# A change to a kernel

A Trainium2 kernel in Tile for eight cores. Each change is traced through the code before it is run; then its result is given, and at the end why.

## The inputs

From the reference program:

~~~python
kernel_name = 'mk_adj_preln_d1_adj_r2_53883b'
_drawn_inputs = setup_float32
def setup_float32(seed: int=0):
    np.random.seed(seed)
    _w = jnp.asarray
    def _rec_inputs():
        import jax
        import jax.numpy as jnp
        _gk = jax.random.key(0)
        x = 8.953e-05 + 1 * jax.random.normal(jax.random.fold_in(_gk, 1), (5000, 64), jnp.float32)
        _w = (1.0 + jnp.arange(5000, dtype=jnp.float32)) ** (-0.5)
        _w = _w / _w.mean()
        _pij = jnp.clip(0.0032 * _w[:, None] * _w[None, :], 0.0, 1.0)
        _a = jax.random.uniform(jax.random.fold_in(_gk, 2), (5000, 5000)) < _pij
        _a = jnp.logical_or(_a, jnp.eye(5000, dtype=bool))
        _af = _a.astype(jnp.float32)
        _af = _af * jax.random.uniform(jax.random.fold_in(_gk, 3), (5000, 5000), jnp.float32, 0.05, 1)
        adj = _af
        return (x, adj)
    x, adj = _rec_inputs()
    def _L0_gnn_setup():
        import jax, jax.numpy as jnp
        import numpy as np
        N = 5000
        F = 64
        H = 64
        EPS = 1e-07
        key = jax.random.key(0)
        k1, k2, k3, k4, k5 = jax.random.split(key, 5)
        x = jax.random.normal(k1, (N, F), dtype=jnp.float32)
        adj_matrix = jax.random.uniform(k2, (N, N), dtype=jnp.float32)
        num_neighbors = jax.random.uniform(k3, (N,), dtype=jnp.float32)
        fc_w = jax.random.normal(k4, (H, 2 * F), dtype=jnp.float32) / np.sqrt(2 * F)
        fc_b = jax.random.normal(k5, (H,), dtype=jnp.float32) * 0.01
        return {'x': x, 'adj_matrix': adj_matrix, 'num_neighbors': num_neighbors, 'fc_w': fc_w, 'fc_b': fc_b}
    _L0_gnn_all = _L0_gnn_setup()
    _L0_gnn_in = {k: v for k, v in _L0_gnn_all.items() if k in ('num_neighbors', 'fc_w', 'fc_b')}
    del _L0_gnn_all
    return {'x': x, 'adj': adj, 'L0_gnn_num_neighbors': _L0_gnn_in['num_neighbors'], 'L0_gnn_fc_w': _L0_gnn_in['fc_w'], 'L0_gnn_fc_b': _L0_gnn_in['fc_b']}
def setup_float32(seed=0):
    import zlib
    import numpy as np
    out = dict(_drawn_inputs(seed))
    spreads = {}
    factors = {}
    for name, (base, spread) in spreads.items():
        noise = np.random.default_rng([zlib.crc32(name.encode()), seed]).standard_normal(out[name].shape)
        drawn = base * np.exp(spread * noise) if base else spread * noise
        out[name] = jnp.asarray(drawn.astype(out[name].dtype))
    for name, factor in factors.items():
        out[name] = (out[name] * factor).astype(out[name].dtype)
    return out
def setup_inputs():
    return {k: jnp.asarray(v).astype(jnp.bfloat16) for k, v in setup_float32(0).items()}
~~~

## The kernel

This version passes the check below.

~~~python
from contextlib import ExitStack
from concourse import bass, mybir
from concourse.libnrt import PhysicalAddress, get_dma_mask_from_physical, logical_to_physical_core_id
from concourse.masks import make_identity
N, F, H, C = 5000, 64, 64, 8
NL = N // C
NT = 5
LAST = NL - 512
Q = N // 4
W = 320
OV = 4 * W - Q
GROUPS = [list(range(C))]
PE_CHUNKS = (4, 0, 2, 2, 2)
OP = mybir.AluOpType
AF = mybir.ActivationFunctionType
ET = mybir.EngineType
def input_shard_spec():
    return {"adj": (("core_a", "core_b", "hbm"), None), "L0_gnn_num_neighbors": (("core_a", "core_b", "hbm"),)}
def col(ch):
    return W * ch - OV if ch else 0
def handle(t):
    return t.tensor if hasattr(t, "tensor") else t
def kernel(tc, ins, outs):
    nc = tc.nc
    bf, f32, u32 = mybir.dt.bfloat16, mybir.dt.float32, mybir.dt.uint32
    x, adj, nn = handle(ins["x"]), handle(ins["adj"]), handle(ins["L0_gnn_num_neighbors"])
    fc_w, fc_b = ins["L0_gnn_fc_w"], ins["L0_gnn_fc_b"]
    out = handle(outs[0])
    def sync_dep(later, earlier, why):
        tc.add_manual_dep(
            later.ins,
            earlier.ins.name,
            mybir.DependencyInfo(mybir.DependencyClass.Sync, mybir.DependencyReason.DATA),
            reason=why,
        )
    with (
        tc.sbuf_pool(name="sb", bufs=1) as sb,
        tc.psum_pool(name="ps", bufs=1) as ps,
        tc.manual_schedule(engines={ET.SP, ET.Activation, ET.DVE, ET.PE, ET.Pool}),
        ExitStack() as stack,
    ):
        A = [sb.tile([128, n, 4 * W], bf, name=f"A{m}") if n else None for m, n in enumerate(PE_CHUNKS)]
        AT = [sb.tile([128, n, 10, 128], bf, name=f"AT{m}") if n else None for m, n in enumerate(PE_CHUNKS)]
        B = [
            sb.tile([128, 4, Q], bf, name="B1") if m == 1 else
            sb.tile([128, 2, 4, W], bf, name="B4") if m == 4 else
            sb.tile([128, 4, 2 * W], bf, name=f"B{m}") if m else None
            for m in range(NT)
        ]
        BT = [sb.tile([128, 4 - n, 5, 4, 32, 2], bf, name=f"BT{m}") if n < 4 else None for m, n in enumerate(PE_CHUNKS)]
        every = [sb.tile([128, C, n * H], bf, name=f"every{n}_{i}") for i, n in enumerate((3, 1, 1))]
        g = sb.tile([128, C, NT * H], bf, name="g")
        xg = sb.tile([128, NT, F], bf, name="xg")
        xo = sb.tile([128, NT, F], bf, name="xo")
        nn_sb = sb.tile([128, NT], bf, name="nn_sb")
        w_sb = sb.tile([H, 2 * F], bf, name="w_sb")
        wn = sb.tile([F, H], bf, name="wn")
        ident = sb.tile([128, 128], bf, name="ident")
        rhs2 = sb.tile([128, H], bf, name="rhs2")
        b_all = sb.tile([128, H], bf, name="b_all")
        mask = sb.tile([128, 1], f32, name="mask")
        def load_piece(eng, m, ch):
            n, first, step = (128, m, 4) if m < 4 else (LAST, 512, 1)
            skip = OV if ch == 1 else 0
            return eng.dma_start(
                out=A[m][0:n, ch, :].rearrange("p (a w) -> p a w", a=4)[:, :, skip:W],
                in_=bass.AP(adj, first * N + col(ch) + skip, [[step * N, n], [Q, 4], [1, W - skip]]),
            )
        def load_group(eng, m, s, c0=0):
            return eng.dma_start(
                out=B[m][:, s, :],
                in_=bass.AP(adj, m * N + 128 * N * s + c0, [[Q, 4], [4 * N, 32], [1, Q - c0]]),
            )
        def load_x(eng, pid):
            row = (pid // 2) * W - ((pid // 2 + 3) // 4) * OV + (pid % 2) * NT
            return eng.dma_start(
                out=xg[:].rearrange("p t f -> p (t f)"),
                in_=bass.AP(x, row * F, [[Q * F, 4], [10 * F, 32], [1, NT * F]]),
            )
        for m in (0, 2, 3, 4):
            nc.vector.memset(A[m][:, 1, :].rearrange("p (a w) -> p a w", a=4)[:, :, 0:OV], 0.0)
        warm = sb.tile([1, 8], f32, name="warm")
        nc.vector.memset(warm[:], 1.0)
        loads = [load_piece(nc.sync, 0, 0), load_piece(nc.scalar, 0, 1)]
        nc.scalar.sqrt(warm[:], warm[:])
        pid_act = nc.scalar.partition_id()
        pid_sp = nc.sync.partition_id()
        load_x(nc.sync, pid_sp)
        loads += [load_piece(nc.sync, 0, 2), load_piece(nc.sync, 0, 3)]
        nc.gpsimd.dma_start(out=w_sb[:], in_=fc_w[:, :])
        make_identity(nc, ident[:])
        nc.gpsimd.memset(xo[:, 4, :], 0.0)
        nc.gpsimd.memset(nn_sb[:, 4:5], 1.0)
        cc = stack.enter_context(
            tc.collective(
                replica_groups=GROUPS, shared_outs=[g[:], *(t[:, 1:C, :] for t in every)], sems=4
            )
        )
        got_g, *got = cc.sems
        pid_pool = nc.gpsimd.partition_id()
        nc.gpsimd.dma_start(out=xo[:, 0:4, :], in_=bass.AP(x, pid_pool * (NL * F), [[4 * F, 128], [1, 4 * F]]))
        nc.gpsimd.dma_start(
            out=xo[0:LAST, 4, :], in_=bass.AP(x, pid_pool * (NL * F) + 512 * F, [[F, LAST], [1, F]])
        )
        nc.gpsimd.dma_start(out=b_all[:], in_=bass.AP(handle(fc_b), 0, [[0, 128], [1, H]]))
        nc.gpsimd.dma_start(out=nn_sb[:, 0:4], in_=bass.AP(nn, 0, [[4, 128], [1, 4]]))
        nc.gpsimd.dma_start(out=nn_sb[0:LAST, 4:5], in_=bass.AP(nn, 512, [[1, LAST], [1, 1]]))
        nc.gpsimd.memset(AT[4][:, :, :, LAST:128], 0.0)
        for i in range(2):
            nc.gpsimd.memset(B[4][:, i, 3, :].bitcast(u32), 0)
        nc.gpsimd.tensor_copy(rhs2[64:128, :], ident[64:128, 64:128])
        nc.vector.memset(mask[:], 1.0)
        for a in range(4):
            nc.vector.memset(mask[32 * a : 32 * a + OV // 10, :], 0.0)
        def load_next(load, *args, ahead=None):
            loads.append(load(nc.sync, *args))
            if ahead:
                sync_dep(loads[-1], loads[-1 - ahead], "keep the queue short")
        for s in range(4):
            load_next(load_group, 1, s, ahead=3)
        for ch in range(2):
            load_next(load_piece, 2, ch, ahead=3)
        for s in range(4):
            load_next(load_group, 2, s, col(2))
        load_next(load_piece, 3, 0)
        load_next(load_piece, 3, 1)
        load_next(load_piece, 4, 0)
        for s in range(4):
            load_next(load_group, 3, s, col(2))
        load_next(load_piece, 4, 1)
        for ch in (2, 3):
            for s in range(3):
                nc.sync.dma_start(
                    out=B[4][:, ch - 2, s, :],
                    in_=bass.AP(adj, (512 + 32 * s) * N + col(ch), [[Q, 4], [N, 32], [1, W]]),
                )
        turned = [ps.tile([128, 5, 128], bf, name=f"turned{i}") for i in range(4)]
        count = [0]
        def next_turned():
            count[0] += 1
            return turned[count[0] % 4]
        def flip_pe(m, ch, halves=(0, 5), copy=nc.scalar.copy):
            n = 128 if m < 4 else LAST
            for k0 in halves:
                buf = next_turned()
                for k in range(5):
                    nc.tensor.transpose(buf[:, k, 0:n], A[m][0:n, ch, k0 + k :: 10], ident[0:n, 0:n])
                copy(AT[m][:, ch, k0 : k0 + 5, 0:n], buf[:, :, 0:n])
        def flip_rows(s):
            src = B[1][:].bitcast(u32)
            dst = BT[1][:].rearrange("p h b s r e -> p s (h b) (r e)").bitcast(u32)
            for c0, c1 in ((0, 1), (1, 4)):
                w = src[:, s, col(c0) // 2 : col(c1) // 2 if c0 else W // 2]
                w = w.rearrange("p (h c b) -> p h b c", h=c1 - c0, b=5)
                nc.vector.transpose(dst[:, s, 5 * c0 : 5 * c1, :].rearrange("p (h b) r -> p h b r", b=5), w)
        def flip_chunk(m, ch, s0=0, s1=4):
            i = ch - 2
            src = B[4][:, i] if m == 4 else B[m][:, :, W * i : W * i + W]
            nc.vector.transpose(
                BT[m][:, i].rearrange("p b s r e -> p s b (r e)").bitcast(u32)[:, s0:s1],
                src.bitcast(u32)[:, s0:s1].rearrange("p s (c b) -> p s b c", b=5),
            )
        tps = next_turned()
        wps = tps[0:F, 0:2, 0:F]
        nc.tensor.transpose(wps[:, 0, :], w_sb[:, 0:F], ident[0:64, 0:64])
        nc.tensor.transpose(wps[:, 1, :], w_sb[:, F : 2 * F], ident[0:64, 0:64])
        nc.scalar.copy(wn[:], wps[:, 1, :])
        nc.scalar.copy(rhs2[0:F, :], wps[:, 0, :])
        flip_pe(0, 0)
        flip_pe(0, 1, (0,))
        def bn_of(st, src, tiles):
            for t in tiles:
                nc.vector.bn_stats(st[:, t, :], src[:, t, :])
        st, st_own = (sb.tile([128, NT, 6], f32, name=k) for k in ("st", "st_own"))
        def moments_of(st, tag):
            mean, d, v = (sb.tile([128, NT], f32, name=f"{k}{tag}") for k in ("mean", "d", "v"))
            nc.vector.tensor_tensor(out=mean[:], in0=st[:, :, 1], in1=st[:, :, 4], op=OP.add)
            nc.vector.tensor_tensor(out=d[:], in0=st[:, :, 1], in1=st[:, :, 4], op=OP.subtract)
            nc.vector.scalar_tensor_tensor(
                out=v[:], in0=st[:, :, 2], scalar=F * 1e-5, in1=st[:, :, 5], op0=OP.add, op1=OP.add
            )
            nc.vector.tensor_scalar(out=mean[:], in0=mean[:], scalar1=0.5, scalar2=None, op0=OP.mult)
            nc.vector.scalar_tensor_tensor(out=d[:], in0=d[:], scalar=0.25, in1=d[:], op0=OP.mult, op1=OP.mult)
            nc.vector.scalar_tensor_tensor(out=v[:], in0=v[:], scalar=1.0 / F, in1=d[:], op0=OP.mult, op1=OP.add)
            nc.scalar.sqrt(v[:], v[:])
            return mean, v
        bn_of(st, xg, range(NT))
        mean, rstd = moments_of(st, "g")
        hc = sb.tile([128, NT, F], bf, name="hc")
        tps = next_turned()
        hT = sb.tile([F, NT, 128], bf, name="hT")
        gps = ps.tile([128, NT, H], f32, name="gps")
        for t in range(NT):
            nc.vector.tensor_scalar(
                out=hc[:, t, :], in0=xg[:, t, :], scalar1=mean[:, t : t + 1], scalar2=0.0, op0=OP.subtract, op1=OP.max
            )
            nc.tensor.transpose(tps[0:F, t, :], hc[:, t, :], ident[:])
        nc.vector.reciprocal(rstd[:], rstd[:])
        flip_rows(0)
        nc.scalar.copy(hT[:], tps[0:F])
        flip_pe(0, 1, (5,))
        for t in range(NT):
            nc.tensor.matmul(gps[:, t, :], hT[:, t, :], wn[:], start=True, stop=True)
        gmine = sb.tile([128, NT * H], bf, name="gmine")
        nc.vector.tensor_tensor(
            out=gmine[:].rearrange("p (t h) -> p t h", t=NT),
            in0=gps[:],
            in1=rstd[:].unsqueeze(2).to_broadcast([128, NT, H]),
            op=OP.mult,
        )
        inc = cc.remote_dma_broadcast_einops(g[:], gmine[:], remote_sem=got_g, repeat="R p f -> S p R f")
        cc.wait_inc(got_g, inc, acquire=[g[:]])
        flip_pe(0, 2)
        flip_pe(0, 3)
        bn_of(st_own, xo, range(NT))
        mean, rstd = moments_of(st_own, "o")
        nne, inv = (sb.tile([128, NT], f32, name=k) for k in ("nne", "inv"))
        nc.vector.tensor_scalar(out=nne[:], in0=nn_sb[:], scalar1=1e-7, scalar2=None, op0=OP.add)
        nc.vector.reciprocal(inv[:], nne[:])
        for s in (1, 2):
            flip_rows(s)
        nc.vector.reciprocal(rstd[:], rstd[:])
        nc.vector.tensor_tensor(out=rstd[:], in0=rstd[:], in1=nne[:], op=OP.mult)
        wide = lambda t: t[:].unsqueeze(2).to_broadcast([128, NT, F])
        ho = sb.tile([128, NT, F], f32, name="ho")
        xb = sb.tile([128, NT, F], f32, name="xb")
        hs = sb.tile([128, NT, 2 * F], bf, name="hs")
        nc.gpsimd.tensor_tensor(
            out=xb[:], in0=xo[:], in1=b_all[:].unsqueeze(1).to_broadcast([128, NT, F]), op=OP.add
        )
        for t in range(NT):
            nc.gpsimd.tensor_scalar(
                out=ho[:, t, :], in0=xo[:, t, :], scalar1=mean[:, t : t + 1], scalar2=0.0, op0=OP.subtract, op1=OP.max
            )
        nc.gpsimd.tensor_tensor(out=hs[:, :, F : 2 * F], in0=xb[:], in1=wide(nne), op=OP.mult)
        nc.gpsimd.tensor_tensor(out=hs[:, :, 0:F], in0=ho[:], in1=wide(rstd), op=OP.mult)
        for a in range(4):
            nc.gpsimd.dma_start(
                out=B[4][32 * a : 32 * a + 16, :, 3, :],
                in_=bass.AP(adj, 608 * N + a * Q + col(2), [[N, 16], [W, 2], [1, W]]),
            )
        nc.gpsimd.dma_start(
            out=B[4][16:128:32, :, 3, :], in_=bass.AP(adj, 624 * N + col(2), [[Q, 4], [W, 2], [1, W]])
        )
        accs = [ps.tile([128, H], f32, name=f"acc{i}") for i in range(3)]
        oT = sb.tile([128, NT, 128], bf, name="oT")
        def weights(m, ch, k):
            i = ch - PE_CHUNKS[m]
            return AT[m][:, ch, k, :] if i < 0 else BT[m][:, i, k // 2, :, :, k % 2].rearrange("p s r -> p (s r)")
        def multiply(m, chunks, start=False, stop=False, ks=range(10)):
            for ch in chunks:
                for k in ks:
                    R, t = 2 * ch + k // 5, k % 5
                    nc.tensor.matmul(
                        accs[m % 3][:],
                        weights(m, ch, k),
                        g[:, R, t * H : (t + 1) * H],
                        start=start and ch == chunks[0] and k == ks[0],
                        stop=stop and ch == chunks[-1] and k == ks[-1],
                    )
        def own(m, start=False, stop=False):
            nc.tensor.matmul(accs[m % 3][:], oT[:, m, :], rhs2[:], start=start, stop=stop)
        def finish(m):
            nc.vector.scalar_tensor_tensor(
                out=every[0][:, 0, m * H : (m + 1) * H] if m < 3 else every[m - 2][:, 0, :],
                in0=accs[m % 3][:],
                scalar=inv[:, m : m + 1],
                in1=xo[:, m, :],
                op0=OP.mult,
                op1=OP.max,
            )
        order = (0, 2, 3, 1)
        flip_rows(3)
        nc.scalar.activation(g[:, 2:4, :], g[:, 2:4, :], AF.Copy, scale=mask[:, 0:1])
        for _ in range(30):
            nc.tensor.matmul(gps[:, 0, :], ident[:], ident[:, 0:H], start=True, stop=True)
        multiply(0, order, start=True)
        flip_pe(2, 0)
        tps = next_turned()
        for t in range(NT):
            nc.tensor.transpose(tps[:, t, :], hs[:, t, :], ident[:])
        nc.scalar.copy(oT[:], tps[:])
        multiply(1, order, start=True)
        flip_pe(2, 1)
        for m in range(2):
            own(m, stop=True)
            finish(m)
        own(2, start=True)
        multiply(2, (0,))
        flip_chunk(2, 2)
        flip_chunk(2, 3)
        multiply(2, (1,))
        flip_pe(3, 0)
        multiply(2, (2, 3), stop=True)
        finish(2)
        flip_pe(3, 1)
        own(3, start=True)
        multiply(3, (0,))
        flip_pe(4, 0)
        multiply(3, (1,))
        own(4, start=True)
        multiply(4, (0,))
        flip_chunk(4, 2, 3, 4)
        flip_chunk(4, 3, 3, 4)
        flip_chunk(3, 2)
        flip_chunk(3, 3)
        flip_pe(4, 1)
        multiply(3, (2, 3), stop=True)
        flip_chunk(4, 2, 0, 3)
        flip_chunk(4, 3, 0, 2)
        finish(3)
        flip_chunk(4, 3, 2, 3)
        multiply(4, (1, 2, 3), stop=True)
        finish(4)
        for arm in tc.SwitchCoreId([ET.Pool], n=256):
            rank = arm.logical % C
            phys = lambda r: logical_to_physical_core_id(arm.logical - rank + r, arm.node_id_4, trn_type="TRN2")
            mask_of = lambda r: get_dma_mask_from_physical(phys(r), phys(0))
            if rank == 0:
                total = sum(bin(mask_of(r)).count("1") for r in range(1, C))
                for sem, buf in zip(got, every):
                    cc.wait_inc(sem, total, acquire=[buf[:, 1:C, :]])
            else:
                to = PhysicalAddress.from_phys(phys(0), node_id=arm.node_id_4)
                for sem, buf in zip(got, every):
                    cc.remote_dma(
                        buf[:, rank, :],
                        buf[:, 0, :],
                        remote_sem=sem,
                        pid=to.pnc,
                        routing_id=to.rid,
                        dma_engine_mask=mask_of(rank),
                    )
        first_sp, first_act = pid_sp == 0, pid_act == 0
        rows = lambda first, step, n, w: bass.AP(out, first * H, [[step * H, n], [NL * H, C], [1, w * H]])
        nc.sync.dma_start(out=rows(0, 4, 128, 3), in_=every[0][:], cond=first_sp)
        nc.sync.dma_start(out=rows(3, 4, 128, 1), in_=every[1][:], cond=first_sp)
        nc.sync.dma_start(out=rows(512, 1, 112, 1), in_=every[2][0:112], cond=first_sp)
        nc.scalar.dma_start(out=rows(624, 1, 1, 1), in_=every[2][112:113], cond=first_act)
~~~

## The check

Each version is built for the chip and then run in the instruction-level simulator with its race detector on. The run must end, and the outputs must be finite and agree with the reference within bounds. A version can fail by a data race, a semaphore race, a deadlock, NaN or inf, wrong values, a read of memory that it has not written, or a refusal by the build. The simulator fills memory that was never written with NaN and refuses most reads of bytes that still belong to an earlier tile. Tile gives a tile its slot at its first write; tiles of one tag take their slots in the order in which the code first writes them, while other ready work may be reordered; a deadlock over slots is found when the kernel is built.

## Change 1, to the kernel above

~~~diff
--- before.py
+++ after.py
@@ -48,11 +48,15 @@
             for m in range(NT)
         ]
         BT = [sb.tile([128, 4 - n, 5, 4, 32, 2], bf, name=f"BT{m}") if n < 4 else None for m, n in enumerate(PE_CHUNKS)]
-        every = [sb.tile([128, C, n * H], bf, name=f"every{n}_{i}") for i, n in enumerate((3, 1, 1))]
+        every = [sb.tile([128, C, n * H], bf, name=f"every{n}") for n in (3, 1)]
+        res4 = sb.tile([128, H], bf, name="res4")
+        every4 = nc.dram_tensor("every4", [C, LAST * H], bf)
         g = sb.tile([128, C, NT * H], bf, name="g")
         xg = sb.tile([128, NT, F], bf, name="xg")
         xo = sb.tile([128, NT, F], bf, name="xo")
-        nn_sb = sb.tile([128, NT], bf, name="nn_sb")
+        nn_row = sb.tile([1, 640], bf, name="nn_row")
+        b_row = sb.tile([1, H], bf, name="b_row")
+        ones = sb.tile([1, 128], bf, name="ones")
         w_sb = sb.tile([H, 2 * F], bf, name="w_sb")
         wn = sb.tile([F, H], bf, name="wn")
         ident = sb.tile([128, 128], bf, name="ident")
@@ -81,6 +85,8 @@
             nc.vector.memset(A[m][:, 1, :].rearrange("p (a w) -> p a w", a=4)[:, :, 0:OV], 0.0)
         warm = sb.tile([1, 8], f32, name="warm")
         nc.vector.memset(warm[:], 1.0)
+        nc.vector.memset(ones[:], 1.0)
+        nc.vector.memset(nn_row[:, NL:640], 1.0)
         loads = [load_piece(nc.sync, 0, 0), load_piece(nc.scalar, 0, 1)]
         nc.scalar.sqrt(warm[:], warm[:])
         pid_act = nc.scalar.partition_id()
@@ -90,10 +96,9 @@
         nc.gpsimd.dma_start(out=w_sb[:], in_=fc_w[:, :])
         make_identity(nc, ident[:])
         nc.gpsimd.memset(xo[:, 4, :], 0.0)
-        nc.gpsimd.memset(nn_sb[:, 4:5], 1.0)
         cc = stack.enter_context(
             tc.collective(
-                replica_groups=GROUPS, shared_outs=[g[:], *(t[:, 1:C, :] for t in every)], sems=4
+                replica_groups=GROUPS, shared_outs=[g[:], *(t[:, 1:C, :] for t in every), every4[1:C, :]], sems=4
             )
         )
         got_g, *got = cc.sems
@@ -102,9 +107,8 @@
         nc.gpsimd.dma_start(
             out=xo[0:LAST, 4, :], in_=bass.AP(x, pid_pool * (NL * F) + 512 * F, [[F, LAST], [1, F]])
         )
-        nc.gpsimd.dma_start(out=b_all[:], in_=bass.AP(handle(fc_b), 0, [[0, 128], [1, H]]))
-        nc.gpsimd.dma_start(out=nn_sb[:, 0:4], in_=bass.AP(nn, 0, [[4, 128], [1, 4]]))
-        nc.gpsimd.dma_start(out=nn_sb[0:LAST, 4:5], in_=bass.AP(nn, 512, [[1, LAST], [1, 1]]))
+        nc.gpsimd.dma_start(out=b_row[:], in_=bass.AP(handle(fc_b), 0, [[H, 1], [1, H]]))
+        nc.gpsimd.dma_start(out=nn_row[:, 0:NL], in_=bass.AP(nn, 0, [[NL, 1], [1, NL]]))
         nc.gpsimd.memset(AT[4][:, :, :, LAST:128], 0.0)
         for i in range(2):
             nc.gpsimd.memset(B[4][:, i, 3, :].bitcast(u32), 0)
@@ -125,9 +129,10 @@
         load_next(load_piece, 3, 0)
         load_next(load_piece, 3, 1)
         load_next(load_piece, 4, 0)
-        for s in range(4):
+        for s in range(3):
             load_next(load_group, 3, s, col(2))
         load_next(load_piece, 4, 1)
+        load_next(load_group, 3, 3, col(2))
         for ch in (2, 3):
             for s in range(3):
                 nc.sync.dma_start(
@@ -153,6 +158,13 @@
                 w = src[:, s, col(c0) // 2 : col(c1) // 2 if c0 else W // 2]
                 w = w.rearrange("p (h c b) -> p h b c", h=c1 - c0, b=5)
                 nc.vector.transpose(dst[:, s, 5 * c0 : 5 * c1, :].rearrange("p (h b) r -> p h b r", b=5), w)
+        def flip_group(m, s):
+            nc.vector.transpose(
+                BT[m][:].rearrange("p i b s r e -> p s (i b) (r e)").bitcast(u32)[:, s].rearrange(
+                    "p (i b) r -> p i b r", b=5
+                ),
+                B[m][:].bitcast(u32)[:, s].rearrange("p (i c b) -> p i b c", i=2, b=5),
+            )
         def flip_chunk(m, ch, s0=0, s1=4):
             i = ch - 2
             src = B[4][:, i] if m == 4 else B[m][:, :, W * i : W * i + W]
@@ -189,7 +201,9 @@
         hc = sb.tile([128, NT, F], bf, name="hc")
         tps = next_turned()
         hT = sb.tile([F, NT, 128], bf, name="hT")
-        gps = ps.tile([128, NT, H], f32, name="gps")
+        gps_all = ps.tile([128, 400], f32, name="gps")
+        gps = gps_all[:, 0 : NT * H].rearrange("p (t h) -> p t h", t=NT)
+        b_ps, nn_ps = gps_all[:, 320:384], gps_all[:, 384 : 384 + NT]
         for t in range(NT):
             nc.vector.tensor_scalar(
                 out=hc[:, t, :], in0=xg[:, t, :], scalar1=mean[:, t : t + 1], scalar2=0.0, op0=OP.subtract, op1=OP.max
@@ -204,18 +218,23 @@
         gmine = sb.tile([128, NT * H], bf, name="gmine")
         nc.vector.tensor_tensor(
             out=gmine[:].rearrange("p (t h) -> p t h", t=NT),
-            in0=gps[:],
+            in0=gps,
             in1=rstd[:].unsqueeze(2).to_broadcast([128, NT, H]),
             op=OP.mult,
         )
         inc = cc.remote_dma_broadcast_einops(g[:], gmine[:], remote_sem=got_g, repeat="R p f -> S p R f")
         cc.wait_inc(got_g, inc, acquire=[g[:]])
         flip_pe(0, 2)
+        nc.tensor.matmul(b_ps, ones[:], b_row[:], start=True, stop=True)
+        for m in range(NT):
+            row = nn_row[:, m:512:4] if m < 4 else nn_row[:, 512:640]
+            nc.tensor.matmul(nn_ps[:, m : m + 1], row, ones[:, 0:1], start=True, stop=True)
+        nc.scalar.copy(b_all[:], b_ps)
         flip_pe(0, 3)
         bn_of(st_own, xo, range(NT))
         mean, rstd = moments_of(st_own, "o")
         nne, inv = (sb.tile([128, NT], f32, name=k) for k in ("nne", "inv"))
-        nc.vector.tensor_scalar(out=nne[:], in0=nn_sb[:], scalar1=1e-7, scalar2=None, op0=OP.add)
+        nc.vector.tensor_scalar(out=nne[:], in0=nn_ps, scalar1=1e-7, scalar2=None, op0=OP.add)
         nc.vector.reciprocal(inv[:], nne[:])
         for s in (1, 2):
             flip_rows(s)
@@ -262,7 +281,7 @@
             nc.tensor.matmul(accs[m % 3][:], oT[:, m, :], rhs2[:], start=start, stop=stop)
         def finish(m):
             nc.vector.scalar_tensor_tensor(
-                out=every[0][:, 0, m * H : (m + 1) * H] if m < 3 else every[m - 2][:, 0, :],
+                out=every[0][:, 0, m * H : (m + 1) * H] if m < 3 else res4[:],
                 in0=accs[m % 3][:],
                 scalar=inv[:, m : m + 1],
                 in1=xo[:, m, :],
@@ -302,15 +321,18 @@
         multiply(4, (0,))
         flip_chunk(4, 2, 3, 4)
         flip_chunk(4, 3, 3, 4)
-        flip_chunk(3, 2)
-        flip_chunk(3, 3)
+        for s in range(4):
+            flip_group(3, s)
         flip_pe(4, 1)
         multiply(3, (2, 3), stop=True)
+        scaled = sb.tile([128, H], f32, name="scaled")
+        nc.scalar.activation(scaled[:], accs[0][:], AF.Copy, scale=inv[:, 3:4])
+        nc.gpsimd.tensor_tensor(out=every[1][:, 0, :], in0=scaled[:], in1=xo[:, 3, :], op=OP.max)
         flip_chunk(4, 2, 0, 3)
         flip_chunk(4, 3, 0, 2)
-        finish(3)
         flip_chunk(4, 3, 2, 3)
-        multiply(4, (1, 2, 3), stop=True)
+        multiply(4, (1, 2))
+        multiply(4, (3,), stop=True)
         finish(4)
         for arm in tc.SwitchCoreId([ET.Pool], n=256):
             rank = arm.logical % C
@@ -320,20 +342,25 @@
                 total = sum(bin(mask_of(r)).count("1") for r in range(1, C))
                 for sem, buf in zip(got, every):
                     cc.wait_inc(sem, total, acquire=[buf[:, 1:C, :]])
+                cc.wait_inc(got[2], total, acquire=[every4[1:C, :]])
             else:
                 to = PhysicalAddress.from_phys(phys(0), node_id=arm.node_id_4)
-                for sem, buf in zip(got, every):
+                sends = [(sem, buf[:, rank, :], buf[:, 0, :]) for sem, buf in zip(got, every)]
+                sends.append((got[2], every4[rank, :], res4[0:LAST, :]))
+                for sem, dst, src in sends:
                     cc.remote_dma(
-                        buf[:, rank, :],
-                        buf[:, 0, :],
+                        dst,
+                        src,
                         remote_sem=sem,
                         pid=to.pnc,
                         routing_id=to.rid,
                         dma_engine_mask=mask_of(rank),
                     )
         first_sp, first_act = pid_sp == 0, pid_act == 0
-        rows = lambda first, step, n, w: bass.AP(out, first * H, [[step * H, n], [NL * H, C], [1, w * H]])
-        nc.sync.dma_start(out=rows(0, 4, 128, 3), in_=every[0][:], cond=first_sp)
-        nc.sync.dma_start(out=rows(3, 4, 128, 1), in_=every[1][:], cond=first_sp)
-        nc.sync.dma_start(out=rows(512, 1, 112, 1), in_=every[2][0:112], cond=first_sp)
-        nc.scalar.dma_start(out=rows(624, 1, 1, 1), in_=every[2][112:113], cond=first_act)
+        rows = lambda m, n: bass.AP(out, m * H, [[4 * H, 128], [NL * H, C], [1, n * H]])
+        nc.scalar.dma_start(out=bass.AP(out, 512 * H, [[H, LAST], [1, H]]), in_=res4[0:LAST, :], cond=first_act)
+        nc.sync.dma_start(out=rows(0, 3), in_=every[0][:], cond=first_sp)
+        nc.sync.dma_start(out=rows(3, 1), in_=every[1][:], cond=first_sp)
+        nc.sync.dma_start(
+            out=bass.AP(out, (NL + 512) * H, [[NL * H, C - 1], [1, LAST * H]]), in_=every4[1:C, :], cond=first_sp
+        )
~~~

### Trace

1. The hunks, in diff order.
   - `every` shrinks to two buffers. `res4` [128,64] and DRAM `every4` [8, 113*64] replace the third.
   - `nn_sb` gives way to `nn_row` [1,640], `b_row` [1,64] and `ones` [1,128], with two DVE memsets. One Pool memset and three broadcast or column loads become two row loads.
   - `shared_outs` gains `every4[1:C, :]`.
   - `load_group(3, 3)` moves behind `load_piece(4, 1)`.
   - `flip_group` is added and replaces two `flip_chunk(3, ...)` calls.
   - `gps` becomes columns 0:320 of `gps_all` [128,400], with `b_ps` at 320:384 and `nn_ps` at 384:389. Six matmuls and an ACT copy are added.
   - `nne` now reads PSUM.
   - `finish(3)` becomes an ACT scale plus a Pool max.
   - The last `multiply(4, ...)` is split.
   - The sends and output DMAs are rewritten.

2. PSUM space. Each `turned` is 5*128*2 = 1280 B, one bank, so four banks. `gps_all` is 400*4 = 1600 B, one bank. `accs` take three. The total is eight of eight, and no matmul output crosses a bank.

3. Do the new matmuls have written, legal operands? `ones` is set by `nc.vector.memset(ones[:], 1.0)`. `nn_row[:, NL:640]` is 15 elements from byte 1250, a multiple of 2, and the DMA fills 0:625; the byte ranges are disjoint. `b_row` is loaded whole. With K = 1, `ones` [1,128] against `b_row` [1,64] gives [128,64], every partition holding the bias. For m = 0, `nn_row[:, 0:512:4]` gives partition p the value nn[4p]; m = 3 gives nn[4p+3]; m = 4 gives nn[512+p], with 1.0 from p = 113. The old `nn_sb` layout was the same, and a product with 1.0 keeps the bf16 value.

4. Do the `start=True` flags lose data in the shared bank? The Trainium skill's PSUM page says that such a matmul clears the bank's written bits but not its data, and that bits matter only to a later accumulating matmul. Every matmul in this bank is a single `start=True, stop=True`, and those into `gps`, `b_ps` and `nn_ps` before the warm matmuls are on disjoint columns. The `gps` values, `b_ps` and the five `nn_ps` columns all survive.

5. Can two engines meet in that bank? DVE reads `gps` for `gmine`; PE then writes `b_ps` and `nn_ps`; ACT reads `b_ps`; DVE reads `nn_ps`; later the thirty warm matmuls write `gps[:, 0, :]`. Where the columns differ, byte overlap alone would not order them, and the PSUM page says that even two reads in one bank and quadrant collide. All are views of the single tile `gps_all`, and Tile orders any same-bank pair of two engines within one tensor. This closes through the tile being one.

6. Do those bank orders form a cycle? The PE order is: `gps` matmuls, `flip_pe(0, 2)`, the bias and nn matmuls, `flip_pe(0, 3)`. The bias matmul waits for `gmine` on DVE, which needs only earlier PE work. It also waits for the `b_row` load, and the nn matmuls wait for the `nn_row` load, both issued on Pool before the broadcast that waits for `gmine`. ACT copies `flip_pe(0, 2)`, then `b_all`, then `flip_pe(0, 3)`. DVE reads `nn_ps` before the work that the warm matmuls precede. All edges point backward in program order.

7. `flip_group(3, s)`. Destination: [128,2,5,4,32,2] becomes [128,4,10,64] bf16, then u32 [128,4,10,32]; slice s is [128,10,32], then [128,2,5,32]. i and b merge because i's step is five b steps. Source: u32 [128,320] with i=2, b=5 gives c = 32, shape [128,2,5,32], word 160i+5c+b. `flip_chunk` started chunk i at W*i = 320i bf16, which is 160i words. s = 0 and s = 3 address their own 32-row group. The four calls cover exactly what the two chunk calls covered, in the 4-D form used by `flip_rows`.

8. Load order. `ahead` is used only for earlier loads, so `loads[-1 - ahead]` is unchanged. The fourth group is still issued on SP before any SP output DMA, and `flip_group(3, 3)` depends on it by tile.

9. Row block 3. `accs[3 % 3]` is `accs[0]`, matching `accs[0][:]`; `inv[:, 3:4]` and `xo[:, 3, :]` match the former `m = 3` operands. ACT may read PSUM and takes a per-partition scale. Pool sees only SBUF: `scaled` in f32 and `xo`. The result is max(acc*inv, xo) as before. ACT does `flip_pe(4, 1)` copies first, so PE's `multiply(4, (1, 2))` is not held behind the scale. Pool's max comes before the `SwitchCoreId` sends.

10. `multiply(4, (1, 2))` has neither flag set; `multiply(4, (3,), stop=True)` stops at ch 3, k 9. `own(4, start=True)` opened `accs[1]`, and `finish(4)` follows into all of `res4`.

11. Does `every4` get all the bytes read? Ranks 1 to 7 each write one row of 7232 elements from `res4[0:113, :]`, 113*64 = 7232. Row 0 is never written, and only `every4[1:C, :]` is read. Shapes differ, [7232] against [113,64], but local DMAs here already pair shapes of equal count, such as `xo[:, 0:4, :]` with [128,256]. Whether `remote_dma` takes a DRAM destination is not in the printed lines; the Trainium skill speaks of remote DMAs into HBM as existing. How it splits 113 rows over a mask is not printed either.

12. Semaphores. `sems=4` gives `got` three entries; `zip(got, every)` now uses two and `got[2]` serves `every4`. `total` counts the seven senders' mask bits, and each sender makes one DMA to `got[2]` with `mask_of(rank)`. One waiter and one kind of increment per semaphore remain.

13. Is the final read of `every4` ordered behind arrival? The SP DMA reads `every4[1:C, :]`, which the Pool wait acquires by the same range. That is the ordering line, provided that DRAM accesses are tracked as tile accesses are; no printed line denies it.

14. Output coverage. `rows(0, 3)` and `rows(3, 1)` write rows 4p to 4p+3, 0 to 511, of all eight blocks. `every4` writes rows 512 to 624 of blocks 1 to 7 from (NL+512)*H with step NL*H. `res4` writes those of block 0 on core 0. All 5000 rows are written once. Core 0's `res4` read on ACT follows `finish(4)`.

15. Weighing. Index, bank and ordering questions close on printed lines. The riskiest new access is the remote write into `every4` and its SP read, closed by `cc.wait_inc(got[2], total, acquire=[every4[1:C, :]])`. What remains is builder behaviour with a DRAM target and 113 rows, which shows no fault in print. The forecast is a pass.

Verdict before the run: it passes the check (chance of passing: 70 in 100).

### Result

The version was refused by the build.

~~~text
AssertionError: tensor_tensor on nc.gpsimd: max with in0 dt.float32, in1 dt.bfloat16 and out dt.bfloat16 has no Pool-engine datapath: with a floating-point out the Pool engine runs only pow, or add, subtract and mult on floating-point inputs (neuron-cc: NCC_IBIR766 "the Pool engine only supports pow/add/subtract/mult for float TensorTensor", or NCC_IXCG966 / NCC_IXCG083 when in0 is a 32- or 64-bit integer); use nc.vector.tensor_tensor
~~~

## Trying a fix

The message refuses a tensor_tensor on nc.gpsimd whose op is max, with in0 float32, in1 bfloat16 and out bfloat16; for a floating-point out, Pool runs only pow, or add, subtract and mult on floating-point inputs. Change 1 added the one line that fits: in0 is `scaled` (f32), in1 is `xo[:, 3, :]` (bf16), out is `every[1][:, 0, :]` (bf16). Step 9 checked only memory access and values. Pool's other tensor_tensor calls are `xb` (add) and two into `hs` (mult), so none repeats the slip. The repair can supply an engine with max. The message names `nc.vector.tensor_tensor`, and `finish` already takes a max on DVE. Moving this op alone keeps the ACT scale; calling `finish(3)` would undo the split and write `res4`, not `every[1]`.

~~~diff
--- before.py
+++ after.py
@@ -328,5 +328,5 @@
         scaled = sb.tile([128, H], f32, name="scaled")
         nc.scalar.activation(scaled[:], accs[0][:], AF.Copy, scale=inv[:, 3:4])
-        nc.gpsimd.tensor_tensor(out=every[1][:, 0, :], in0=scaled[:], in1=xo[:, 3, :], op=OP.max)
+        nc.vector.tensor_tensor(out=every[1][:, 0, :], in0=scaled[:], in1=xo[:, 3, :], op=OP.max)
         flip_chunk(4, 2, 0, 3)
         flip_chunk(4, 3, 0, 2)
~~~

DVE takes the max with both inputs in SBUF from partition 0. It waits for `scaled`, hence for `multiply(3, (2, 3), stop=True)`, whose `flip_group` calls precede it on DVE, so no cycle arises. The Pool sends wait for `every[1]` through Tile. The refusal came before the remote sends were traced, so the DRAM `every4`, its [7232] against [113, 64] shapes and the split of 113 rows may hide a second fault. That is the main risk. Chance of passing: 66 in 100.

The patched version passed the check.

The run confirms that the refusal is gone and that the remote writes into `every4` pass this check; the patched version was not run on a chip. The patch cures the fault. It gives up the max on Pool: later DVE flips queue behind `scaled`. The place after `flip_chunk(4, 3, 0, 2)`, where `finish(3)` stood, would serve too. "Step 9 checked only memory access and values" is false: that step also checked ACT and Pool order.

## Why change 1 failed

Whether an engine can reach its operands and whether it can compute the op are separate questions, and the second decides this case. The rule comes from the message: a floating-point `tensor_tensor` has no `max` on Pool. Before the change the max was in `finish(3)`, a `nc.vector.scalar_tensor_tensor` with `op1=OP.max`, on DVE. Pool's earlier `op1=OP.max`, in the line that fills `ho`, is in `tensor_scalar`, a different instruction.

On a chip. The build refuses this version, so no program exists and nothing reaches a chip.

The trace in hindsight. Step 9 went wrong. It wrote "Pool sees only SBUF" and went on to "The result is max(acc*inv, xo) as before", assuming without a check that Pool runs this op in this instruction form. The passing kernel gave no example of it: its `tensor_tensor` calls on Pool use `OP.add` and `OP.mult` only, and its `OP.max` on Pool sits in `tensor_scalar`. That contrast was visible before the run and called for a check of the op on this engine.

Step 15 then placed the remaining risk in the remote write into `every4`. The patched version passes with those sends unchanged, so they hide no second fault from this check. Steps 2, 3 and 11, recounted, hold: eight banks, 15 padding elements from byte 1250, and 7232 elements. Step 13 misnames `cc.wait_inc` a Pool wait: by default it executes nothing and holds no engine, and core 0's later reads and writes of `every4[1:C, :]` wait for the count. The order that the step concludes still holds.

To carry over. When a change moves an elementwise operation to the Pool engine, check the ALU op and dtypes of that very instruction form: by the message, a floating-point `tensor_tensor` there runs pow, add, subtract and mult but not max. A max accepted in `tensor_scalar` on Pool does not vouch for `tensor_tensor`.
